# A change to a kernel

A Trainium2 kernel in raw Bass. Each change is traced through the code before it is run; then its result is given, and at the end why.

## The inputs

The reference program's inputs, by name, type and shape:

~~~text
L0_attn_emb: float32 [8, 256, 128]
L0_attn_W1: float32 [128, 128]
L0_attn_W2: float32 [128, 128]
L0_attn_W3: float32 [128, 128]
L0_attn_Wo: float32 [128, 128]
L0_ffn_Wqkv: float32 [6, 128, 3072]
L0_ffn_q_scale: float32 [6, 64]
L0_ffn_k_scale: float32 [6, 64]
L0_ffn_Wo: float32 [6, 1024, 128]
L0_ffn_ln_g: float32 [6, 128]
L0_ffn_ln_b: float32 [6, 128]
L0_ffn_W1: float32 [6, 128, 682]
L0_ffn_b1: float32 [6, 682]
L0_ffn_W2: float32 [6, 341, 128]
L0_ffn_b2: float32 [6, 128]
L0_c: float32 [8, 128]
L0_wmod: float32 [128, 768]
~~~

## The kernel

This version passes the check below. Parts that the changes do not touch are left out, as marked.

~~~python
from contextlib import ExitStack
import concourse.bass as bass
from concourse import mybir
ACT = mybir.ActivationFunctionType
ALU = mybir.AluOpType
AX = mybir.AxisListType
F32 = mybir.dt.float32
BF16 = mybir.dt.bfloat16
F32R = mybir.dt.float32r
P = 128
B, N, E = 8, 256, 128
T = B * N
DEPTH = 6
AH, AD = 8, 16
AG = E // AD
AW = 32
AT = N // AH
H, D = 16, 64
INNER = H * D
W = 32
SPAN = 64
U = N // P
HC = H // 2
VD = D + 1
ON = 66
VW = (H // 2) * (D + 1) + 8
HID = 341
HT = [(0, 128), (128, 128), (256, HID - 256)]
SLOTS = DEPTH * B
LAG = 3
CH = 512
NC = T // CH
# ... lines 33 to 38 stand in the diff
C_END = C_ROPE1 + AG * AT
L_G, L_B, L_B2, L_BA, L_BG, L_END = 0, 1, 2, 4, 7, 10
def build(nc, xT, w1s, w2s, w3T, woT, cT, wmod, wqkv, scales, wo, params, w1, w2, consts, out):
    with ExitStack() as ctx:
        def sb(name, shape, dt=F32):
            return ctx.enter_context(nc.sbuf_tensor(name, shape, dt))
        def sem(name):
            return ctx.enter_context(nc.semaphore(name))
        cst = sb("cst", [P, C_END])
        ident = cst[:, C_ID:C_ID + P]
        mean_w = cst[:, C_MEAN:C_MEAN + P]
        sum2_w = cst[:, C_SUM2:C_SUM2 + P]
        ident_bf = sb("ident_bf", [P, P], BF16)
        mask_bf = sb("mask_bf", [P, 2, 4, SPAN], BF16)
        x1 = sb("x1", [P, T])
        h0 = sb("h0", [P, B * HP])
        h1 = sb("h1", [P, B * HP])
        mod = sb("mod", [P, 6, B])
        gate = sb("gate", [P, 2, B])
# ... lines 58 to 64 left out
        w2_sb = sb("w2_sb", [P, 3, E])
        par = sb("par", [P, L_END])
# ... lines 67 to 78 left out
        f_a1 = sb("f_a1", [P, 2, CH])
        f_a2 = sb("f_a2", [P, CH])
        f_a3 = sb("f_a3", [P, NC, CH])
        f_x, f_c = f_a1[:, 0, 0:N], f_a1[:, 0, N:2 * N]
        f_y, f_r = f_a1[:, 1, 0:N], f_a1[:, 1, N:2 * N]
        f_sq = f_a2[:, 0:N]
        f_ga = f_a3[:, :, :].rearrange("p a b -> p (a b)").rearrange("p (k i t) -> p k i t", k=2, i=4)
        f_g, f_a = f_ga[:, 0, 0:3, :], f_ga[:, 1, 0:3, :]
# ... lines 87 to 108 left out
        ln_xc = take(2048, NC, CH)
        ln_sq = take(4096, NC, CH)
        ln_r = take(6144, NC, CH)
# ... lines 112 to 127 left out
        a_pts = [h[:, 0:2048].rearrange("p (a b c) -> p a b c", a=8, b=2) for h in (h1, h0)]
# ... lines 129 to 134 left out
        ps = ctx.enter_context(nc.psum_tensor("ps", [P, 8, 512], F32))
# ... lines 136 to 145 left out
        f_shifted f_mean f_centred f_squared f_var f_log f_rstd f_normed f_scaled
        f_high f_split w1_high w1_ready
        f_gate_up f_value_up f_gated f_prod f_down f_done
        w_high wq_ready wk_ready wv_ready rope_even rope_odd x_high x_split q_proj k_proj v_proj squared roped
        normed guarded logged inverted rope_added q_scaled k_scaled q_turned k_turned q_copied k_copied v_copied v_moved
        scored maxed centred exped p_turned p_copied attended recip o_normed
        o_turned o_copied projected att_done final_done stored pe_waited pool_waited
        """.split()
        s = {n: sem(n) for n in names}
        x1_c = x1[:, :].rearrange("p (c t) -> p c t", c=NC)
        def ln_mean(pe, c):
            pe.matmul(ps[:, c, :], mean_w, x1_c[:, c, :], start=True, stop=True).then_inc(s["ln_mean"], 1)
        def ln_var(pe, c, k):
            pe.wait_ge(s["ln_squared"], NC * k + c + 1)
            pe.matmul(ps[:, 4 + c, :], mean_w, ln_sq[:, c, :], start=True, stop=True).then_inc(s["ln_var"], 1)
        def ln_centre(dve, c, k):
            dve.wait_ge(s["ln_mean"], NC * k + c + 1)
            dve.tensor_tensor(ln_xc[:, c, :], x1_c[:, c, :], ps[:, c, :], ALU.subtract).then_inc(s["ln_centred"], 1)
        def ln_divide(dve, c, k):
            dve.wait_ge(s["ln_rstd"], NC * k + c + 1)
            dve.wait_ge(s["ln_centred"], NC * k + c + 1)
            dve.tensor_tensor(ln_xc[:, c, :], ln_xc[:, c, :], ln_r[:, c, :], ALU.mult).then_inc(s["ln_normed"], 1)
        def ln_square(act, c, k):
            act.wait_ge(s["ln_centred"], NC * k + c + 1)
            act.activation(ln_sq[:, c, :], ln_xc[:, c, :], ACT.Square).then_inc(s["ln_squared"], 1)
        def ln_inverse(act, c, k):
            act.wait_ge(s["ln_var"], NC * k + c + 1)
            act.activation(ln_r[:, c, :], ps[:, 4 + c, :], ACT.Ln, bias=1e-5).then_inc(s["ln_log"], 1)
            act.wait_ge(s["ln_log"], NC * k + c + 1)
            act.activation(ln_r[:, c, :], ln_r[:, c, :], ACT.Exp, scale=-0.5).then_inc(s["ln_rstd"], 1)
        credited = """
        f_shifted f_mean f_centred f_squared f_var f_log f_rstd f_normed f_scaled
        f_high f_split w1_high w1_ready
        f_gate_up f_value_up f_gated f_prod f_down f_done
        w_high wq_ready wk_ready wv_ready rope_even rope_odd x_high x_split q_proj k_proj v_proj squared roped
        normed guarded logged inverted rope_added q_scaled k_scaled q_turned k_turned q_copied k_copied v_copied v_moved
        scored maxed centred exped p_turned p_copied attended recip o_normed
        o_turned o_copied projected att_done
# ... lines 184 to 187 left out
        def of_sequence(h, f, late=0):
            return h[:, bass.ds((f & (B - 1)) * HP + (1 - late), N)]
        def snap(engine, value):
            return value if isinstance(value, int) else engine.snap(value)
        block = ctx.enter_context(nc.Block())
        @block.sync
        def _(sp):
            sp.dma_start(a_cT, cT).then_inc(s["c_loaded"], 16)
            sp.dma_start(mean_w, consts[:, C_MEAN:C_MEAN + P]).then_inc(s["mean_loaded"], 16)
            sp.dma_start(x1[:, :], xT).then_inc(s["x_loaded"], 16)
# ... lines 198 to 214 left out
            def load_up(layer):
                sp.wait_ge(s["w1_ready"], CREDIT + B * layer)
                sp.dma_start(w1_sb[:, :], w1[layer, :, :]).then_inc(s["w_1_loaded"], 16)
            def load_norm(layer):
                sp.wait_ge(s["f_scaled"], CREDIT + B * layer)
                sp.dma_start(par[:, L_G:L_B2], params[layer, :, L_G:L_B2]).then_inc(s["p_n_loaded"], 16)
            def load_hidden(layer):
                sp.wait_ge(s["f_prod"], CREDIT + 3 * B * layer)
                sp.dma_start(par[:, L_BA:L_END], params[layer, :, L_BA:L_END]).then_inc(s["p_h_loaded"], 16)
            def load_down(layer):
                sp.wait_ge(s["f_down"], CREDIT + B * layer)
                sp.dma_start(w2_sb[:, 0:2, :], w2[layer, 0:256, :].rearrange("(c p) e -> p c e", p=P))\
                  .then_inc(s["w_2_loaded"], 16)
                sp.dma_start(w2_sb[0:HT[2][1], 2, :], w2[layer, 256:HID, :]).then_inc(s["w_2_loaded"], 16)
                sp.wait_ge(s["f_done"], CREDIT + B * layer)
                sp.dma_start(par[:, L_B2:L_BA], params[layer, :, L_B2:L_BA]).then_inc(s["p_o_loaded"], 16)
            def move_v(pair, m):
                n = 2 * pair + m
                moved = CREDIT + 16 * (18 * pair + 10 * m)
                sp.wait_ge(s["v_copied"], CREDIT + n + 1)
# ... lines 235 to 253 left out
            def layer_body(layer, more):
                first = snap(sp, layer * B)
                if more:
                    load_qkv(layer + 1)
                load_up(layer)
                load_out(layer)
                two_steps(snap(sp, first + 1))
                load_norm(layer)
                two_steps(snap(sp, first + 2))
                load_hidden(layer)
                two_steps(snap(sp, first + 3))
                load_down(layer)
                with sp.Fori(LAG, B if more else B - 1) as b:
                    two_steps(sp.snap(first + b + 1))
            load_qkv(0)
            sp.wait_ge(s["zeroed"], 6)
            two_steps(0)
            layer_body(0, True)
# ... lines 272 to 281 stand in the diff
            pool.memset(v_nat[:, :, :, :], 1.0).then_inc(s["zeroed"], 1)
            pool.memset(w1_hi[:, :, :].bitcast(F32), 0.0).then_inc(s["zeroed"], 1)
            pool.memset(w1_lo[:, :, :].bitcast(F32), 0.0).then_inc(s["zeroed"], 1)
            pool.memset(k_t[:, :, :], 0.0).then_inc(s["zeroed"], 1)
            def low(pair, m):
                n = 2 * pair + m
                col = (pair & (B - 1)) * HP + P * m
                pool.wait_ge(s["x_high"], CREDIT + 2 * n + 2)
                pool.tensor_tensor(x_lo[0:64, m, :], h0[0:64, bass.ds(col + 1, P)],
                                   x_hi[0:64, m, :].bitcast(F32), ALU.subtract).then_inc(s["x_split"], 1)
                pool.wait_ge(s["x_split"], CREDIT + 2 * n + 1)
                pool.tensor_tensor(x_lo[64:128, m, :], h0[64:128, bass.ds(col, P)],
                                   x_hi[64:128, m, :].bitcast(F32), ALU.subtract).then_inc(s["x_split"], 1)
                pool.wait_ge(s["x_split"], CREDIT + 2 * n + 2)
            def rotate(pair, m, j):
                n = 2 * pair + m
                pool.wait_ge(s["roped"], CREDIT + 4 * n + 2 * j + 2)
                pool.tensor_tensor(t_cos[:, m, j, :], t_cos[:, m, j, :], t_sin[:, j, :], ALU.add)\
# ... lines 300 to 314 left out
            def split_weights(layer, j):
                pool.wait_ge(s["w_high"], CREDIT + 3 * layer + j + 1)
                w = slice(INNER * j, INNER * j + INNER)
                pool.tensor_tensor(wqkv_lo[:, w], wqkv_sb[:, w], wqkv_hi[:, w].bitcast(F32), ALU.subtract)\
                    .then_inc(s[("wq_ready", "wk_ready", "wv_ready")[j]], 16)
            def split_up(layer):
                pool.wait_ge(s["w1_high"], CREDIT + layer + 1)
                pool.tensor_tensor(w1_lo[:, :, 0:HID], w1_sb[:, :].rearrange("p (k c) -> p k c", k=2),
                                   w1_hi[:, :, 0:HID].bitcast(F32), ALU.subtract).then_inc(s["w1_ready"], B)
            def divide(f):
                pool.wait_ge(s["f_rstd"], CREDIT + f + 1)
                pool.wait_ge(s["f_centred"], CREDIT + f + 1)
                pool.wait_ge(s["f_split"], CREDIT + f)
                pool.tensor_tensor(f_y, f_c, f_r, ALU.mult).then_inc(s["f_normed"], 1)
            def scale_norm(f):
# ... lines 330 to 332 left out
                pool.tensor_scalar(f_y, f_y, par[:, L_G:L_G + 1], par[:, L_B:L_B + 1],
                                   ALU.mult, ALU.add).then_inc(s["f_scaled"], 1)
            def rest(f):
                pool.wait_ge(s["f_high"], CREDIT + f + 1)
                pool.tensor_tensor(f_lo[:, :], f_y, f_hi[:, :].bitcast(F32), ALU.subtract).then_inc(s["f_split"], 1)
# ... lines 338 to 388 left out
            pool.memset(h0[:, :].rearrange("p (b t) -> p b t", b=B)[:, :, 0:1], 0.0).then_inc(s["zeroed"], 1)
# ... lines 390 to 400 left out
            with pool.Fori(0, DEPTH - 1) as layer:
                first = pool.snap(layer * B)
                with pool.Fori(LAG, 6) as b:
                    slot(pool.snap(first + b))
                slot(pool.snap(first + 6), after=6, layer=layer + 1)
                slot(pool.snap(first + 7), after=7, layer=layer + 1)
                with pool.Fori(8, 10) as b:
                    slot(pool.snap(first + b))
                slot(pool.snap(first + 10), after=2, layer=layer + 1)
            with pool.Fori(SLOTS - 5, SLOTS - 2) as g:
                slot(pool.snap(g))
            slot(SLOTS - 2, more=False)
            slot(SLOTS - 1, ahead=False)
            for f in (SLOTS - 2, SLOTS - 1):
# ... lines 415 to 418 left out
        def _(pe):
            pe.wait_ge(s["mean_loaded"], 16)
            pe.wait_ge(s["x_loaded"], 16)
            for c in range(NC):
# ... lines 423 to 425 left out
            for k in range(6):
                mm = pe.matmul(ps[:, 7, B * k:B * k + B], a_wm[:, E * k:E * k + E], a_sil, start=True, stop=True)
            mm.then_inc(s["mod_mm"], 1)
            for c in range(NC):
                if c == NC - 1:
# ... lines 431 to 435 left out
            for u in range(T // P):
                mm = pe.matmul(ps[:, 4 + u // 4, P * (u % 4):][:, 0:P], a_h[:, P * u:P * u + P], a_w3,
                               start=True, stop=True)
            mm.then_inc(s["a_v_mm"], 1)
            for n, w in enumerate((a_w1, a_w2)):
                for g in range(AG):
# ... lines 442 to 444 left out
                    for j in range(4):
                        mm = pe.matmul(ps[32 * j:32 * j + 32, i % 4, :], w[:, g, :],
                                       a_h[:, CH * j:CH * j + CH], start=True, stop=True)
                    mm.then_inc(s["a_proj"], 1)
# ... lines 449 to 458 left out
            def a_scores(i, k, half):
                pe.wait_ge(s["a_staged"], 2 * i + 2)
                pe.wait_ge(s["a_exped"], CREDIT + 8 * i - 4 + 4 * half)
                for q in range(4):
                    j, c = 2 * half + q % 2, q // 2
                    mm = pe.matmul(ps[:, j, N * c:N * c + N], a_qs[32 * j:32 * j + 32, k, c, :],
                                   a_ks[32 * j:32 * j + 32, k, :], start=True, stop=True,
                                   tile_position=(32 * j, 0))
                mm.then_inc(s["a_scored"], 1)
            def turn(bank, c, src):
                width = src.shape[1]
                for t in range(2):
                    r = slice(64 * t, 64 * t + 64)
                    mm = pe.transpose(ps[0:width, bank + t, 64 * c:64 * c + 64], src[r], ident[r, r],
                                      tile_position=(64 * t, 0))
                return mm
            def a_turn(i, half):
# ... lines 476 to 478 left out
                for q in range(4):
                    for kh in range(2):
                        mm = turn(4, 2 * q + kh, a_p[:, 4 * half + q, P * kh:P * kh + P])
                mm.then_inc(s["a_turned"], 1)
            def a_attend(i, k):
                pe.wait_ge(s["a_pt_ready"], CREDIT + 2 * i + 2)
                pe.wait_ge(s["a_v_staged"], i + 1)
                if not (isinstance(i, int) and i == 0):
                    pe.wait_ge(s["a_o_copied"], i)
                for c in range(2):
                    for kh in range(2):
                        for j in range(4):
                            mm = pe.matmul(ps[32 * j:32 * j + 32, 6, P * c:P * c + P], a_vs[:, k, j, kh, :],
                                           a_pts[k][:, 2 * j + c, kh, :], start=(kh == 0), stop=(kh == 1),
                                           tile_position=(0, 32 * j), skip_group_check=True)
                mm.then_inc(s["a_pv"], 1)
            def a_turn_o(i):
                pe.wait_ge(s["a_o_copied"], i + 1)
                pe.wait_ge(s["a_o_ready"], CREDIT + i)
                for c in range(2):
                    mm = pe.transpose(ps[:, 7, P * c:P * c + P], a_of[:, c, :], ident)
                mm.then_inc(s["a_o_turned"], 1)
# ... lines 501 to 523 left out
            def a_out(c):
                for b in (2 * c, 2 * c + 1):
                    for k in range(2):
                        mm = pe.matmul(ps[:, c, N * (b % 2) + P * k:][:, 0:P],
                                       a_o[:, c, k, b % 2, :, :].rearrange("p h d -> p (h d)"), a_wo,
                                       start=True, stop=True)
                mm.then_inc(s["a_out_mm"], 1)
# ... lines 531 to 552 left out
            def k(pair, m, gates=False):
                n = 2 * pair + m
                pe.wait_ge(s["v_copied"], CREDIT + n)
                pe.wait_ge(s["wk_ready"], CREDIT + n + 1)
                if gates:
                    pe.wait_ge(s["f_gated"], CREDIT + 3 * (pair - 1 - LAG) + 1)
# ... lines 559 to 565 left out
            def project_in(m, j, bank):
                for c in range(2):
                    w = slice(INNER * j + 512 * c, INNER * j + 512 * c + 512)
                    pe.matmul(ps[:, bank + c, :], x_lo[:, m, :], wqkv_hi[:, w], start=True, stop=False)
                for c in range(2):
                    w = slice(INNER * j + 512 * c, INNER * j + 512 * c + 512)
                    pe.matmul(ps[:, bank + c, :], x_hi[:, m, :], wqkv_lo[:, w], start=False, stop=False)
                    mm = pe.matmul(ps[:, bank + c, :], x_hi[:, m, :], wqkv_hi[:, w], start=False, stop=True)
                return mm
            def turn_k(pair, m):
                n = 2 * pair + m
                pe.wait_ge(s["k_scaled"], CREDIT + n + 1)
                if m:
                    pe.wait_ge(s["att_done"], CREDIT + pair)
                    pe.wait_ge(s["f_prod"], CREDIT + 3 * (pair - LAG) + 3)
                else:
                    pe.wait_ge(s["f_done"], CREDIT + pair - LAG)
                    pe.wait_ge(s["f_centred"], CREDIT + pair - 1)
                pe.sem_inc(s["pe_waited"], 1)
                for c in range(H // 2):
                    mm = turn(0, c, t_cos[:, m, 1, P * c:P * c + P])
                mm.then_inc(s["k_turned"], 1)
            def turn_q(pair, m):
                n = 2 * pair + m
                pe.wait_ge(s["q_scaled"], CREDIT + n + 1)
                pe.wait_ge(s["o_normed"], CREDIT + 2 * n - 1)
                pe.sem_inc(s["pe_waited"], 1)
                for c in range(H // 2):
                    mm = turn(4, c, t_cos[:, m, 0, P * c:P * c + P])
                mm.then_inc(s["q_turned"], 1)
            def scores(pair, m, g):
# ... lines 597 to 601 left out
                for w in range(2):
                    first = int(m == 0 and w == 0)
                    for c in range(2):
                        r = slice(D * c, D * c + D)
                        pe.matmul(ps[D * w:D * w + D, 4 * g + c, 0:4 * SPAN], ident_bf[r, r],
                                  mask_bf[r, first, :, :].rearrange("p a b -> p (a b)"),
                                  start=True, stop=False, skip_group_check=True, tile_position=(D * c, D * w))
                for hh in range(4):
                    for w in range(4):
                        for c in range(2):
                            r = slice(D * c, D * c + D)
                            mm = pe.matmul(ps[W * w:W * w + W, 4 * g + c, SPAN * hh:SPAN * hh + SPAN],
# ... lines 614 to 617 left out
                mm.then_inc(s["scored"], 1)
            def turn_p(pair, m, g):
                n = 2 * pair + m
                if g == 0:
                    pe.wait_ge(s["centred"], CREDIT + 2 * n + 2)
# ... lines 623 to 626 left out
                for hh in range(4):
                    mm = turn(4, hh, s_sb[:, g, 2 * hh:2 * hh + 2, :].rearrange("p c k -> p (c k)"))
                mm.then_inc(s["p_turned"], 1)
            def attend(pair, m, g, over_q=True):
# ... lines 631 to 639 left out
                for hh in range(4):
                    for w in range(4):
                        for c in range(2):
                            r = slice(D * c, D * c + D)
                            h = 4 * g + hh
                            mm = pe.matmul(ps[W * w:W * w + W, 4 - 2 * g + c, ON * hh:ON * hh + ON],
                                           p_t[r, h, W * w:W * w + W], v_sb[r, m, w, VD * h:VD * h + ON],
                                           start=True, stop=True, skip_group_check=True,
                                           tile_position=(D * c, W * w))
                mm.then_inc(s["attended"], 1)
            def turn_o(pair, m):
                n = 2 * pair + m
                pe.wait_ge(s["o_normed"], CREDIT + 2 * n + 2)
                pe.sem_inc(s["pe_waited"], 1)
                for c in range(H // 2):
                    mm = turn(2, c, o_n[:, P * c:P * c + P])
                mm.then_inc(s["o_turned"], 1)
            def project_out(pair, half):
                if half == 0:
                    pe.wait_ge(s["o_copied"], CREDIT + 2 * pair + 2)
                    pe.wait_ge(s["w_a_loaded"], 16 * layer_of(pair) + 16)
                    pe.wait_ge(s["centred"], CREDIT + 4 * pair + 5 if not isinstance(pair, int) or pair < SLOTS - 1
                               else CREDIT + 4 * pair + 4)
                for c in range(4 * half, 4 * half + 4):
                    mm = pe.matmul(ps[:, 0, 0:N], wo_sb[:, c, :], o_t[:, c, :], start=(c == 0),
# ... lines 665 to 678 stand in the diff
                pe.matmul(out, w1_hi[:, k, w], f_lo[:, :], start=False, stop=False, skip_group_check=True)
                return pe.matmul(out, w1_hi[:, k, w], f_hi[:, :], start=False, stop=True, skip_group_check=True)
# ... lines 681 to 704 stand in the diff
                scores(g, 0, 0)
                scores(g, 0, 1)
                if ahead:
                    q(g + 1, 0)
                if ff:
                    gates_up(g - LAG)
                if out:
                    project_out(g - 1, 0)
                if ahead:
                    k(g + 1, 0, gates=ff)
                turn_p(g, 0, 0)
                if out:
                    project_out(g - 1, 1)
                turn_p(g, 0, 1)
                if ff:
                    values_up(g - LAG)
                attend(g, 0, 0)
                attend(g, 0, 1, over_q=ahead)
                turn_k(g, 1)
                turn_q(g, 1)
                if ahead:
                    v(g + 1, 0)
                turn_o(g, 0)
                scores(g, 1, 0)
                scores(g, 1, 1)
                if ahead:
                    q(g + 1, 1)
                    k(g + 1, 1)
                turn_p(g, 1, 0)
                if ff:
                    down(g - LAG)
                turn_p(g, 1, 1)
                if out:
                    mean(g - 1)
                attend(g, 1, 0)
                attend(g, 1, 1, over_q=ahead)
# ... lines 741 to 746 stand in the diff
                    v(g + 1, 1)
# ... lines 748 to 761 stand in the diff
            pe.wait_ge(s["ln_log"], 2 * NC)
            k(0, 0)
            v(0, 0)
            pe.wait_ge(s["roped"], CREDIT + 2)
            pe.wait_ge(s["squared"], CREDIT + 1)
            q(0, 1)
            k(0, 1)
            turn_k(0, 0)
            turn_q(0, 0)
            v(0, 1)
            slot(0, out=False, ff=False)
            with pe.Fori(1, LAG) as g:
                slot(pe.snap(g), ff=False)
            with pe.Fori(LAG, SLOTS - 1) as g:
                slot(pe.snap(g))
            slot(SLOTS - 1, ahead=False)
# ... lines 778 to 788 stand in the diff
            act.wait_ge(s["c_loaded"], 16)
            act.activation(a_sil, a_cT, ACT.Exp, scale=-1.0).then_inc(s["silu_e"], 1)
            for c in range(NC):
                ln_square(act, c, 0)
            act.wait_ge(s["mod_mm"], 1)
            act.activation(mod[:, :, :].rearrange("p k b -> p (k b)"), ps[:, 7, 0:6 * B], ACT.Copy)\
               .then_inc(s["mod_ready"], 1)
            for c in range(NC):
                ln_inverse(act, c, 0)
            def round_weights(layer, j):
                act.wait_ge(s["w_q_loaded"], 16 * layer + 16)
                act.wait_ge(s[("q_proj", "k_proj", "v_proj")[j]], CREDIT + 16 * layer)
                w = slice(INNER * j, INNER * j + INNER)
                act.activation(wqkv_hi[:, w], wqkv_sb[:, w], ACT.Copy).then_inc(s["w_high"], 1)
            def round_up(layer):
                act.wait_ge(s["w_1_loaded"], 16 * layer + 16)
                act.wait_ge(s["f_value_up"], CREDIT + 2 * B * layer)
                act.activation(w1_hi[:, :, 0:HID], w1_sb[:, :].rearrange("p (k c) -> p k c", k=2), ACT.Copy)\
# ... lines 807 to 821 left out
            def a_exps(i, half):
                act.wait_ge(s["a_negated"], 2 * i + half + 1)
                act.wait_ge(s["a_turned"], CREDIT + 2 * i - 1 + half)
                for q in range(4):
                    k = 4 * half + q
                    act.activation(a_p[:, k, :], ps[:, 2 * half + q // 2, N * (q % 2):][:, 0:N], ACT.Exp,
                                   bias=a_nmax[:, k:k + 1], scale=AH ** -0.5).then_inc(s["a_exped"], 1)
# ... lines 829 to 847 left out
            def high(pair, m):
# ... lines 849 to 851 left out
                act.wait_ge(s["f_done"], CREDIT + pair - (B - 1))
                act.activation(x_hi[0:64, m, :], h0[0:64, bass.ds(col + 1, P)], ACT.Copy).then_inc(s["x_high"], 1)
                act.activation(x_hi[64:128, m, :], h0[64:128, bass.ds(col, P)], ACT.Copy).then_inc(s["x_high"], 1)
# ... lines 855 to 860 left out
            def inverse_norms(pair, m):
                n = 2 * pair + m
                act.wait_ge(s["guarded"], CREDIT + n + 1)
                act.activation(norml[:, :], norm2[:, :], ACT.Ln, scale=2.0 ** 24).then_inc(s["logged"], 1)
# ... lines 865 to 867 left out
                act.activation(rnorm[:, :], norml[:, :], ACT.Exp, scale=-0.5, bias=8.317766166719343)\
# ... lines 869 to 883 left out
            def copy_v(pair, m):
                act.wait_ge(s["v_proj"], CREDIT + 2 * pair + m + 1)
                act.wait_ge(s["v_moved"], CREDIT + 16 * (18 * pair + 8 * m))
                act.activation(v_nat[:, :, :, 0:D].rearrange("p c h d -> p h c d"),
                               pair_of_banks(3).rearrange("p a (h c d) -> p (a h) c d", h=4, c=2),
                               ACT.Copy).then_inc(s["v_copied"], 1)
            def exps(pair, m, g):
                n = 2 * pair + m
                act.wait_ge(s["centred"], CREDIT + 2 * n + g + 1)
# ... lines 893 to 897 left out
                act.wait_ge(s["attended"], CREDIT + 2 * n)
                act.activation(p_t[:, 4 * g:4 * g + 4, :].rearrange("p c (t k) -> p t c k", t=2),
                               pair_of_banks(2)[:, :, 0:4 * SPAN].rearrange("p t (c k) -> p t c k", c=4),
                               ACT.Copy)\
                   .then_inc(s["p_copied"], 1)
            def copy_o(pair, m):
                n = 2 * pair + m
                act.wait_ge(s["o_turned"], CREDIT + n + 1)
                act.wait_ge(s["projected"], CREDIT + pair)
                act.activation(o_t[:, :, P * m:P * m + P].rearrange("p c (t k) -> p t c k", t=2),
                               pair_of_banks(1).rearrange("p t (c k) -> p t c k", c=8), ACT.Copy)\
                   .then_inc(s["o_copied"], 1)
            def shift(f):
                act.wait_ge(s["att_done"], CREDIT + f + 1)
                act.wait_ge(s["f_centred"], CREDIT + f)
                act.activation(f_x[0:64], of_sequence(h1, f)[0:64], ACT.Copy).then_inc(s["f_shifted"], 1)
                act.activation(f_x[64:128], of_sequence(h1, f, 1)[64:128], ACT.Copy).then_inc(s["f_shifted"], 1)
            def square(f):
# ... lines 916 to 945 stand in the diff
                copy_p(g, 0, 0)
                exps(g, 0, 1)
                if ahead:
                    high(g + 1, 1)
                copy_p(g, 0, 1)
                if ahead:
                    square_of(g + 1, 0, 0)
                    square_of(g + 1, 0, 1)
                copy_k(g, 1)
                copy_q(g, 1)
                if out:
                    shift(g - 1)
                copy_o(g, 0)
                if ahead:
                    copy_v(g + 1, 0)
                    inverse_norms(g + 1, 0)
                exps(g, 1, 0)
                if norm:
                    round_norm(g - 2)
# ... lines 965 to 982 left out
                if out:
                    inverse_deviation(g - 1)
# ... lines 985 to 1008 left out
            square_of(0, 1, 0)
            square_of(0, 1, 1)
            copy_k(0, 0)
            copy_q(0, 0)
            copy_v(0, 1)
            inverse_norms(0, 1)
            slot(0, ff=False, norm=False, out=False)
            slot(1, ff=False, norm=False)
            slot(2, ff=False, after=2, layer=0)
            with act.Fori(0, DEPTH - 1) as layer:
                first = act.snap(layer * B)
                with act.Fori(LAG, 6) as b:
                    slot(act.snap(first + b))
                slot(act.snap(first + 6), after=6, layer=layer + 1)
                slot(act.snap(first + 7), after=7, layer=layer + 1)
                with act.Fori(8, 10) as b:
                    slot(act.snap(first + b))
                slot(act.snap(first + 10), after=2, layer=layer + 1)
            with act.Fori(SLOTS - 5, SLOTS - 2) as g:
# ... lines 1028 to 1041 stand in the diff
                dve.sem_inc(s[name], CREDIT)
            dve.wait_ge(s["silu_e"], 1)
            dve.tensor_scalar(a_sil, a_sil, 1.0, None, ALU.add).then_inc(s["silu_1"], 1)
            dve.wait_ge(s["silu_1"], 1)
            dve.reciprocal(a_sil, a_sil).then_inc(s["silu_r"], 1)
            dve.wait_ge(s["silu_r"], 1)
            dve.tensor_tensor(a_sil, a_sil, a_cT, ALU.mult).then_inc(s["silu_ready"], 1)
            dve.wait_ge(s["x_loaded"], 16)
            for c in range(NC):
                ln_centre(dve, c, 0)
            dve.wait_ge(s["mod_ready"], 1)
            for n, k in enumerate((2, 5)):
                dve.tensor_scalar(gate[:, n, :], mod[:, k, :], 0.25, None, ALU.max).then_inc(s["gate_abs"], 1)
                dve.wait_ge(s["gate_abs"], 2 * n + 1)
                dve.scalar_tensor_tensor(gate[:, n, :], mod[:, k, :], -1.0, gate[:, n, :], ALU.mult, ALU.max)\
                   .then_inc(s["gate_abs"], 1)
                dve.tensor_scalar(mod[:, k, :], mod[:, k, :], 0.0, 2.0, ALU.is_ge, ALU.mult)\
                   .then_inc(s["gate_sign"], 1)
            dve.wait_ge(s["gate_sign"], 2)
            dve.wait_ge(s["gate_abs"], 4)
            for n, k in enumerate((2, 5)):
                dve.scalar_tensor_tensor(gate[:, n, :], mod[:, k, :], -1.0, gate[:, n, :], ALU.add, ALU.mult)\
                   .then_inc(s["gate_sign"], 1)
            for k in (1, 4):
                dve.tensor_scalar(mod[:, k, :], mod[:, k, :], 1.0, None, ALU.add).then_inc(s["gate_sign"], 1)
            dve.wait_ge(s["gate_sign"], 6)
            xc = ln_xc.rearrange("p c t -> p (c t)")
            for b in range(B):
# ... lines 1070 to 1072 left out
                dve.tensor_scalar(a_h[:, N * b:N * b + N], xc[:, N * b:N * b + N], mod[:, 1, b:b + 1],
                                  mod[:, 0, b:b + 1], ALU.mult, ALU.add).then_inc(s["ln_scaled"], 1)
# ... lines 1075 to 1081 left out
            for n, dst in enumerate((a_q, a_k)):
                for g in range(AG):
                    i = n * AG + g
                    dve.wait_ge(s["a_proj"], i + 1)
                    dve.tensor_tensor(dst[:, g, :].rearrange("p (i t) -> p i t", t=AT),
                                      ps[:, i % 4, :].rearrange("p (i t) -> p i t", t=AT),
                                      tab[:, g, :].unsqueeze(1).to_broadcast([P, CH // AT, AT]), ALU.mult)\
                       .then_inc(s["a_roped"], 1)
            def a_stage(i, k):
                if not isinstance(i, int) or i >= 2:
# ... lines 1092 to 1145 left out
            def a_residual(c):
                dve.wait_ge(s["a_out_mm"], c + 1)
                for b in (2 * c, 2 * c + 1):
                    dve.scalar_tensor_tensor(x1[:, N * b:N * b + N], ps[:, c, N * (b % 2):][:, 0:N],
                                             gate[:, 0, b:b + 1], x1[:, N * b:N * b + N], ALU.mult, ALU.add)\
                       .then_inc(s["x1_ready"], 1)
            def modulate(c):
                ln_divide(dve, c, 1)
                dve.wait_ge(s["ln_normed"], NC + c + 1)
                for b in (2 * c, 2 * c + 1):
                    dve.tensor_scalar(h0[:, HP * b + 1:HP * b + HP], xc[:, N * b:N * b + N], mod[:, 4, b:b + 1],
                                      mod[:, 3, b:b + 1], ALU.mult, ALU.add).then_inc(s["h0_ready"], 1)
# ... lines 1158 to 1167 left out
            for c in range(1, NC):
# ... lines 1169 to 1184 left out
            def norms(pair, m):
                n = 2 * pair + m
                for j in range(2):
                    dve.wait_ge(s["squared"], CREDIT + 2 * n + 1 + j)
                    dve.wait_ge(s["logged"], CREDIT + n)
                    dve.tensor_reduce(norm2[:, H * j:H * j + H], sq[:, j, :].rearrange("p (h d) -> p h d", h=H),
                                      AX.X, ALU.add).then_inc(s["normed"], 1)
                dve.wait_ge(s["normed"], CREDIT + 2 * n + 2)
                dve.tensor_scalar(norm2[:, :], norm2[:, :], 1e-24, None, ALU.max).then_inc(s["guarded"], 1)
            def centre(pair, m, g):
# ... lines 1195 to 1199 left out
                   .then_inc(s["maxed"], 1)
                dve.wait_ge(s["maxed"], CREDIT + 2 * n + g + 1)
                dve.wait_ge(s["p_turned"], CREDIT + 2 * n)
                dve.tensor_tensor(s_sb[:, g, :, :].rearrange("p (h a) k -> p a h k", a=2), src,
                                  mx.unsqueeze(3).to_broadcast([P, 2, 4, SPAN]), ALU.subtract).then_inc(s["centred"], 1)
            def normalise(pair, m, g):
                n = 2 * pair + m
                dve.wait_ge(s["attended"], CREDIT + 2 * n + g + 1)
                o = pair_of_banks(2 - g)[:, :, 0:4 * ON].rearrange("p a (h k) -> p a h k", h=4)
                rd = rden[:, HC * g:HC * g + HC].rearrange("p (a h) -> p a h", a=2)
                dve.reciprocal(rd, o[:, :, :, D]).then_inc(s["recip"], 1)
                dve.wait_ge(s["recip"], CREDIT + 2 * n + g + 1)
                dve.wait_ge(s["o_turned"], CREDIT + n)
                dve.tensor_tensor(o_n[:, HC * D * g:HC * D * (g + 1)]
                                  .rearrange("p (h a d) -> p a h d", a=2, h=4), o[:, :, :, 0:D],
                                  rd.unsqueeze(3).to_broadcast([P, 2, 4, D]), ALU.mult)\
                   .then_inc(s["o_normed"], 1)
            def residual(pair):
# ... lines 1218 to 1229 stand in the diff
                    size = HT[i][1]
                    if i < 2:
# ... lines 1232 to 1244 stand in the diff
                centre(g, 0, 1)
                if ahead:
                    rope_products(g + 1, 0, 0)
                    rope_products(g + 1, 0, 1)
                if out:
                    residual(g - 1)
                if ff:
                    products(g - LAG)
                normalise(g, 0, 0)
                normalise(g, 0, 1)
                if ahead:
                    norms(g + 1, 0)
                centre(g, 1, 0)
                centre(g, 1, 1)
                if ahead:
                    rope_products(g + 1, 1, 0)
                    rope_products(g + 1, 1, 1)
                if ff:
                    add(g - LAG)
                if out:
                    subtract_mean(g - 1)
                normalise(g, 1, 0)
                normalise(g, 1, 1)
                if ahead:
                    norms(g + 1, 1)
            def final(b):
                dve.wait_ge(s["f_done"], CREDIT + SLOTS - B + b + 1)
                dve.scalar_tensor_tensor(x1[:, N * b:N * b + N], h0[:, HP * b + 1:HP * b + HP], gate[:, 1, b:b + 1],
                                         x1[:, N * b:N * b + N], ALU.mult, ALU.add).then_inc(s["final_done"], 1)
            dve.wait_ge(s["h0_ready"], B)
            dve.wait_ge(s["a_pt_ready"], CREDIT + 4 * AH)
            dve.wait_ge(s["a_pv"], CREDIT + 2 * AH)
            for m in range(U):
                rope_products(0, m, 0)
                rope_products(0, m, 1)
                norms(0, m)
            dve.memset(h1[:, :].rearrange("p (b t) -> p b t", b=B)[:, :, 0:1], 0.0)
            slot(0, out=False, ff=False)
            with dve.Fori(1, LAG) as g:
                slot(dve.snap(g), ff=False)
# ... lines 1285 to 1298 stand in the diff
    c = np.zeros((P, C_END), f)
    c[:, C_ID:C_ID + P] = np.eye(P, dtype=f)
    c[:, C_MEAN:C_MEAN + P] = f(1 / 128)
    i = np.arange(P)
    c[:, C_SUM2:C_SUM2 + P] = (i[:, None] // 32 == i[None] // 32) & (i[:, None] % 16 == i[None] % 16)
    slot = np.arange(SPAN)[None]
    place = (i % W)[:, None]
    for first in range(2):
        seen = (slot >= place) & (slot <= place + W) & (slot >= W * first * (i % D < W)[:, None])
        at = C_MASK + SPAN * first
        c[:, at:at + SPAN] = np.where(seen, f(0), f(NEG))
    half = np.arange(0, D, 2, dtype=f)
    inv = f(1) / f(10000.0) ** (half / f(D))
    t = np.arange(N, dtype=f)
    freqs = (t[:, None] * inv[None]).astype(f)
    base = (half + f(0.4 * D)) / f(1.4 * D)
    power = (t - f(N // 2)) / f(W // 2)
    scale = (base[None] ** power[:, None]).astype(f)
# ... lines 1317 to 1325 left out
    both = np.concatenate([np.cos(fr), np.sin(fr) * sign], -1).reshape(AT, AG, 2 * AD)
# ... lines 1327 to 1367 left out
~~~

## The check

Each version is built for the chip and then run in the instruction-level simulator with its race detector on. The run must end, and the outputs must be finite and agree with the reference within bounds. A version can fail by a data race, a semaphore race, a deadlock, NaN or inf, wrong values, a read of memory that it has not written, or a refusal by the build. The simulator fills memory that was never written with NaN and refuses most reads of bytes that still belong to an earlier tile.

## Change 1, to the kernel above

~~~diff
--- before.py
+++ after.py
@@ -33,6 +33,7 @@
 HP = N + 1
 NEG = -1e30
 CREDIT = 8
+LAST_BANKS = {SLOTS - 3: (7, 6, 1), SLOTS - 2: (4, 5, 2), SLOTS - 1: (7, 6, 1)}
 C_ID, C_MEAN, C_SUM2, C_MASK = 0, 128, 256, 384
 C_ROPE = C_MASK + 2 * SPAN
 C_ROPE1 = C_ROPE + U * 4 * D
@@ -272,10 +273,10 @@
             with sp.Fori(1, DEPTH - 1) as layer:
                 layer_body(layer, True)
             layer_body(DEPTH - 1, False)
-            for c in range(NC):
-                sp.wait_ge(s["final_done"], 2 * c + 2)
-                sp.dma_start(out[:, CH * c:CH * c + CH], x1[:, CH * c:CH * c + CH]).then_inc(s["stored"], 16)
-            sp.wait_ge(s["stored"], 16 * NC)
+            for first, end in ((0, 2), (2, 4), (4, 6), (6, 7), (7, 8)):
+                sp.wait_ge(s["final_done"], end)
+                sp.dma_start(out[:, N * first:N * end], x1[:, N * first:N * end]).then_inc(s["stored"], 16)
+            sp.wait_ge(s["stored"], 16 * 5)
         @block.gpsimd
         def _(pool):
             pool.memset(v_sb[:, :, :, :], 1.0).then_inc(s["a_zeroed"], 1)
@@ -665,14 +666,16 @@
                                    stop=(c == H // 2 - 1), skip_group_check=True)
                 if half:
                     mm.then_inc(s["projected"], 1)
-            def mean(f):
+            def mean(f, bank=1):
                 pe.wait_ge(s["f_shifted"], CREDIT + 2 * f + 2)
-                pe.matmul(ps[:, 1, 0:N], mean_w, f_x, start=True, stop=True).then_inc(s["f_mean"], 1)
+                pe.matmul(ps[:, bank, 0:N], mean_w, f_x, start=True, stop=True).then_inc(s["f_mean"], 1)
             def variance(f):
                 pe.wait_ge(s["f_squared"], CREDIT + f + 1)
-                pe.wait_ge(s["o_normed"], CREDIT + 4 * SLOTS if isinstance(f, int) and f == SLOTS - 1
-                           else CREDIT + 4 * f + 8)
+                pe.wait_ge(s["o_normed"], CREDIT + 4 * f + 8)
                 pe.matmul(ps[:, 2, 0:N], mean_w, f_sq, start=True, stop=True).then_inc(s["f_var"], 1)
+            def last_variance(f):
+                pe.wait_ge(s["f_squared"], CREDIT + f + 1)
+                pe.matmul(ps[:, 3, N:2 * N], mean_w, f_sq, start=True, stop=True).then_inc(s["f_var"], 1)
             def up(out, k, i):
                 w = slice(P * i, P * i + P)
                 pe.matmul(out, w1_lo[:, k, w], f_hi[:, :], start=True, stop=False, skip_group_check=True)
@@ -681,24 +684,33 @@
             def gates_up(f):
                 pe.wait_ge(s["f_split"], CREDIT + f + 1)
                 pe.wait_ge(s["w1_ready"], CREDIT + f + 1)
-                g = f + LAG if not isinstance(f, int) else min(f + LAG, SLOTS - 1)
-                pe.wait_ge(s["v_copied"], CREDIT + 2 * g + 2)
+                pe.wait_ge(s["v_copied"], CREDIT + 2 * (f + LAG) + 2)
                 up(ps[:, 7, 0:N], 1, 2).then_inc(s["f_gate_up"], 1)
-                pe.wait_ge(s["centred"], CREDIT + 4 * g + 1)
+                pe.wait_ge(s["centred"], CREDIT + 4 * (f + LAG) + 1)
                 up(ps[:, 1, 0:N], 1, 0)
                 up(ps[:, 1, N:2 * N], 1, 1).then_inc(s["f_gate_up"], 1)
             def values_up(f):
                 pe.wait_ge(s["f_gated"], CREDIT + 3 * f + 3)
                 up(ps[:, 1, 0:N], 0, 0)
                 up(ps[:, 1, N:2 * N], 0, 1).then_inc(s["f_value_up"], 1)
-                pe.wait_ge(s["att_done"], CREDIT + (f + LAG if not isinstance(f, int) else min(f + LAG, SLOTS)))
+                pe.wait_ge(s["att_done"], CREDIT + f + LAG)
                 up(ps[:, 0, 0:N], 0, 2).then_inc(s["f_value_up"], 1)
-            def down(f):
+            def last_up(f):
+                a, b, c = LAST_BANKS[f]
+                pe.wait_ge(s["f_split"], CREDIT + f + 1)
+                pe.wait_ge(s["w1_ready"], CREDIT + f + 1)
+                up(ps[:, a, 0:N], 1, 2)
+                up(ps[:, a, N:2 * N], 0, 2).then_inc(s["f_gate_up"], 1)
+                up(ps[:, b, 0:N], 1, 0)
+                up(ps[:, b, N:2 * N], 1, 1).then_inc(s["f_gate_up"], 1)
+                up(ps[:, c, 0:N], 0, 0)
+                up(ps[:, c, N:2 * N], 0, 1).then_inc(s["f_value_up"], 2)
+            def down(f, bank=0):
                 pe.wait_ge(s["f_prod"], CREDIT + 3 * f + 3)
                 pe.wait_ge(s["w_2_loaded"], 32 * layer_of(f) + 32)
                 for i in range(3):
                     size = HT[i][1]
-                    mm = pe.matmul(ps[:, 0, 0:N], w2_sb[0:size, i, :], f_a[0:size, i, :],
+                    mm = pe.matmul(ps[:, bank, 0:N], w2_sb[0:size, i, :], f_a[0:size, i, :],
                                    start=(i == 0), stop=(i == 2))
                 mm.then_inc(s["f_down"], 1)
             def slot(g, out=True, ff=True, ahead=True):
@@ -741,6 +753,10 @@
                 if ahead:
                     turn_k(g + 1, 0)
                     turn_q(g + 1, 0)
+                else:
+                    pe.wait_ge(s["v_copied"], CREDIT + 2 * SLOTS)
+                    pe.wait_ge(s["f_centred"], CREDIT + SLOTS - 1)
+                    last_up(SLOTS - 3)
                 if out:
                     variance(g - 1)
                 if ahead:
@@ -748,14 +764,6 @@
                 if out:
                     pe.wait_ge(s["f_log"], CREDIT + g)
                 turn_o(g, 1)
-            def last_down(f):
-                pe.wait_ge(s["f_gated"], CREDIT + 3 * f)
-                pe.wait_ge(s["f_centred"], CREDIT + SLOTS)
-                pe.wait_ge(s["f_prod"], CREDIT + 3 * f)
-                gates_up(f)
-                pe.wait_ge(s["f_done"], CREDIT + f)
-                values_up(f)
-                down(f)
             pe.wait_ge(s["zeroed"], 6)
             pe.wait_ge(s["bf_ready"], 2)
             q(0, 0)
@@ -778,11 +786,15 @@
             pe.wait_ge(s["f_done"], CREDIT + SLOTS - LAG)
             project_out(SLOTS - 1, 0)
             project_out(SLOTS - 1, 1)
-            pe.wait_ge(s["f_centred"], CREDIT + SLOTS - 1)
-            mean(SLOTS - 1)
-            variance(SLOTS - 1)
-            for f in range(SLOTS - LAG, SLOTS):
-                last_down(f)
+            down(SLOTS - 3, 7)
+            pe.wait_ge(s["o_normed"], CREDIT + 4 * SLOTS)
+            last_up(SLOTS - 2)
+            mean(SLOTS - 1, 3)
+            last_variance(SLOTS - 1)
+            down(SLOTS - 2, 4)
+            pe.wait_ge(s["f_done"], CREDIT + SLOTS - 2)
+            last_up(SLOTS - 1)
+            down(SLOTS - 1, 7)
         @block.scalar
         def _(act):
             act.preload_act_table_set("natural_log_exp_and_others")
@@ -916,30 +928,30 @@
                 act.wait_ge(s["f_centred"], CREDIT + f + 1)
                 act.wait_ge(s["f_var"], CREDIT + f)
                 act.activation(f_sq, f_c, ACT.Square).then_inc(s["f_squared"], 1)
-            def inverse_deviation(f):
+            def inverse_deviation(f, var=ps[:, 2, 0:N]):
                 act.wait_ge(s["f_var"], CREDIT + f + 1)
                 act.wait_ge(s["f_normed"], CREDIT + f)
-                act.activation(f_r, ps[:, 2, 0:N], ACT.Ln, bias=1e-5).then_inc(s["f_log"], 1)
+                act.activation(f_r, var, ACT.Ln, bias=1e-5).then_inc(s["f_log"], 1)
                 act.wait_ge(s["f_log"], CREDIT + f + 1)
                 act.activation(f_r, f_r, ACT.Exp, scale=-0.5).then_inc(s["f_rstd"], 1)
             def round_norm(f):
                 act.wait_ge(s["f_scaled"], CREDIT + f + 1)
                 act.wait_ge(s["f_value_up"], CREDIT + 2 * f)
                 act.activation(f_hi[:, :], f_y, ACT.Copy).then_inc(s["f_high"], 1)
-            def gates(f):
-                act.preload_act_table_set("gelu_and_others")
+            def gates(f, gate_2=7, gates_01=1):
                 act.wait_ge(s["p_h_loaded"], 16 * layer_of(f) + 16)
                 act.wait_ge(s["f_prod"], CREDIT + 3 * f)
                 for i in (2, 0, 1):
                     size = HT[i][1]
                     if i != 1:
                         act.wait_ge(s["f_gate_up"], CREDIT + 2 * f + (1 if i == 2 else 2))
-                    act.activation(f_g[0:size, i, :], ps[0:size, 7 if i == 2 else 1, N * (i % 2):][:, 0:N], ACT.Gelu,
-                                   bias=par[0:size, L_BG + i:L_BG + i + 1]).then_inc(s["f_gated"], 1)
-                act.preload_act_table_set("natural_log_exp_and_others")
+                    act.activation(f_g[0:size, i, :], ps[0:size, gate_2 if i == 2 else gates_01, N * (i % 2):][:, 0:N],
+                                   ACT.Gelu, bias=par[0:size, L_BG + i:L_BG + i + 1]).then_inc(s["f_gated"], 1)
             def slot(g, ff=True, norm=True, out=True, ahead=True, more=True, after=None, layer=None):
                 if ff:
+                    act.preload_act_table_set("gelu_and_others")
                     gates(g - LAG)
+                    act.preload_act_table_set("natural_log_exp_and_others")
                 exps(g, 0, 0)
                 if after == 7:
                     round_weights(layer, 2)
@@ -1028,14 +1040,17 @@
                 slot(act.snap(g))
             slot(SLOTS - 2, more=False)
             slot(SLOTS - 1, ahead=False, more=False)
+            act.preload_act_table_set("gelu_and_others")
+            gates(SLOTS - 3, 7, 6)
+            round_norm(SLOTS - 2)
             shift(SLOTS - 1)
             square(SLOTS - 1)
-            inverse_deviation(SLOTS - 1)
-            gates(SLOTS - 3)
-            round_norm(SLOTS - 2)
-            gates(SLOTS - 2)
+            act.preload_act_table_set("natural_log_exp_and_others")
+            inverse_deviation(SLOTS - 1, ps[:, 3, N:2 * N])
+            act.preload_act_table_set("gelu_and_others")
+            gates(SLOTS - 2, 4, 5)
             round_norm(SLOTS - 1)
-            gates(SLOTS - 1)
+            gates(SLOTS - 1, 7, 6)
         @block.vector
         def _(dve):
             for name in credited:
@@ -1218,12 +1233,12 @@
                 dve.wait_ge(s["projected"], CREDIT + pair + 1)
                 dve.tensor_tensor(of_sequence(h1, pair), ps[:, 0, 0:N], of_sequence(h0, pair), ALU.add)\
                    .then_inc(s["att_done"], 1)
-            def subtract_mean(f):
+            def subtract_mean(f, bank=1):
                 dve.wait_ge(s["f_mean"], CREDIT + f + 1)
                 dve.wait_ge(s["f_normed"], CREDIT + f)
                 dve.wait_ge(s["f_squared"], CREDIT + f)
-                dve.tensor_tensor(f_c, f_x, ps[:, 1, 0:N], ALU.subtract).then_inc(s["f_centred"], 1)
-            def products(f):
+                dve.tensor_tensor(f_c, f_x, ps[:, bank, 0:N], ALU.subtract).then_inc(s["f_centred"], 1)
+            def products(f, values_01=ps[:, 1, :], value_2=ps[:, 0, 0:N]):
                 dve.wait_ge(s["f_down"], CREDIT + f)
                 dve.wait_ge(s["p_h_loaded"], 16 * layer_of(f) + 16)
                 for i in range(3):
@@ -1232,13 +1247,14 @@
                         dve.wait_ge(s["f_gated"], CREDIT + 3 * f + i + 2)
                     if i != 1:
                         dve.wait_ge(s["f_value_up"], CREDIT + 2 * f + (1 if i == 0 else 2))
-                    dve.scalar_tensor_tensor(f_a[0:size, i, :], ps[0:size, 0 if i == 2 else 1, N * (i % 2):][:, 0:N],
+                    dve.scalar_tensor_tensor(f_a[0:size, i, :],
+                                             (value_2 if i == 2 else values_01[:, N * i:N * i + N])[0:size],
                                              par[0:size, L_BA + i:L_BA + i + 1], f_g[0:size, i, :],
                                              ALU.add, ALU.mult).then_inc(s["f_prod"], 1)
-            def add(f):
+            def add(f, bank=0):
                 dve.wait_ge(s["f_down"], CREDIT + f + 1)
                 dve.wait_ge(s["p_o_loaded"], 16 * layer_of(f) + 16)
-                dve.scalar_tensor_tensor(of_sequence(h0, f), ps[:, 0, 0:N], par[:, L_B2:L_B2 + 1],
+                dve.scalar_tensor_tensor(of_sequence(h0, f), ps[:, bank, 0:N], par[:, L_B2:L_B2 + 1],
                                          of_sequence(h1, f), ALU.add, ALU.add).then_inc(s["f_done"], 1)
             def slot(g, out=True, ff=True, ahead=True):
                 centre(g, 0, 0)
@@ -1285,14 +1301,22 @@
             with dve.Fori(LAG, SLOTS - 1) as g:
                 slot(dve.snap(g))
             slot(SLOTS - 1, ahead=False)
-            residual(SLOTS - 1)
-            subtract_mean(SLOTS - 1)
+            def last(f):
+                a, b, c = LAST_BANKS[f]
+                products(f, ps[:, c, :], ps[:, a, N:2 * N])
             for b in range(B - LAG):
                 final(b)
-            for b in range(B - LAG, B):
-                products(SLOTS - B + b)
-                add(SLOTS - B + b)
-                final(b)
+            last(SLOTS - 3)
+            residual(SLOTS - 1)
+            add(SLOTS - 3, 7)
+            final(B - 3)
+            subtract_mean(SLOTS - 1, 3)
+            last(SLOTS - 2)
+            add(SLOTS - 2, 4)
+            final(B - 2)
+            last(SLOTS - 1)
+            add(SLOTS - 1, 7)
+            final(B - 1)
 def constants():
     import numpy as np
     f = np.float32
~~~

### Trace

**Step 1. Hunks in order.**
- `LAST_BANKS`: banks (gate/value 2, gates 0/1, values 0/1) for f = 45, 46, 47 (SLOTS = 48).
- SP: four output DMAs become five, on `final_done` 2, 4, 6, 7, 8, with `stored` 80.
- PE `mean` and `down` take a bank. `variance`, `gates_up` and `values_up` lose their clamps. `last_variance` (bank 3, N:2N) and `last_up` are new.
- PE slot 47 runs `last_up(45)` before `variance(46)`. `last_down` goes, and the tail is rewritten.
- ACT: `inverse_deviation` and `gates` take PSUM operands, the table preloads move to the callers, and the tail is reordered.
- DVE: `subtract_mean`, `products` and `add` take banks, and the tail is reordered.

**Step 2. Clamps.** In slot 47, `variance(46)` waits `o_normed` at CREDIT + 4·46 + 8 = CREDIT + 192. `normalise` gives 2 per n over 96 n, which is 192, so this is reachable. `gates_up(44)` waits `v_copied` CREDIT + 96 and `centred` CREDIT + 189, as min(47, 47) did. `values_up(44)` waits `att_done` CREDIT + 47, met by `residual(46)`. No remaining caller passes f above 44 to those two.

**Step 3. Are banks 7, 6 and 1 free for `last_up(45)` in slot 47?**
- Banks 6 and 7 hold V, which `copy_v` reads through `pair_of_banks(3)`; `v_copied` CREDIT + 96 covers all 96 copies.
- Bank 7 also held gate 2 of f = 44, read by ACT. `values_up(44)` has already waited `f_gated` CREDIT + 135.
- Bank 1 held the values of 44, and `down(44)` waited `f_prod` CREDIT + 135. It held scores (47, 1, 0), and `turn_p(47,1,0)` waited `centred` 2n + 2. It held mean 46, and `f_centred` CREDIT + 47 counts `subtract_mean(46)`.

All three banks are free on PE's own waits.

**Step 4. Can those waits in slot 47 form a cycle?** `last_up(45)` needs `f_split` CREDIT + 46, from `rest(45)`, which needs `round_norm(45)`. ACT issues that as `round_norm(g - 2)` in slot 47, printed ahead of `inverse_deviation(46)`. It needs `f_value_up` CREDIT + 90, which `values_up(44)` gives earlier in PE's slot. `f_centred` 47 needs `mean(46)`, earlier on PE, and `f_normed` 46 from `divide(45)`. `inverse_deviation(46)` comes later and needs `variance(46)`, which follows `last_up(45)`. The chain runs forward. The body of Pool's slot is left out; it is unchanged.

**Step 5. Counts.** `last_up` increments `f_gate_up` twice and `f_value_up` once by 2.
- f = 45: both go from 90 to 92.
- f = 46: both reach 94.
- f = 47: both reach 96.

`gates(45)` waits 91 and 92; `products(45)` waits 91 and 92; `round_norm(46)` waits `f_value_up` 92. The jump of 2 rides on the final matmul, so neither value wait passes early. The Trainium skill's PSUM page ("PSUM — Partial Sum Buffer") has an engine-attached update fire on completion, and its TensorE page has matmuls complete in program order.

**Step 6. Two groups in one bank, and collisions.** In bank 7, gate 2 takes 0:N and value 2 takes N:2N. The second `start=True` clears bits, not data, over the bank. The first group has had its last matmul, so nothing is lost. The PSUM page forbids two engines on one bank and quadrant at once. `f_gate_up` fires only after both halves are written, so ACT's read does not meet PE. DVE reads value 2 at i = 2, after waiting `f_gated` 3f + 3 at i = 1, so ACT has left. Bank 6 has ACT alone, and bank 1 has DVE alone.

**Step 7. PE tail, first part.** `f_done` CREDIT + 45 is met by `add(44)`, which frees bank 0 for `project_out(47)`. `down(45, 7)` waits `f_prod` CREDIT + 138: both readers of bank 7 are finished. DVE runs `last(45)` before `residual(47)`. `last(45)` needs only `gates(45)`, first in ACT's tail, and `last_up(45)`, already issued. `residual(47)` then serves `att_done` 48 for `shift(47)`. `add(45, 7)` waits `f_down` CREDIT + 46.

**Step 8. `last_up(46)`, banks 4, 5, 2.** Banks 4 and 5 were read by `normalise(47,1,0)`, bank 2 by `normalise(47,1,1)`; `o_normed` CREDIT + 192 covers both. Bank 2 was then the variance of 46, and `f_log` CREDIT + 47 was waited before `turn_o(47,1)`. The turned output in banks 2 and 3 is read by `copy_o`, and `project_out` waited `o_copied` CREDIT + 96. `f_split` 47 needs `round_norm(46)`, which ACT places before `shift(47)`. It needs `f_scaled` 47, whose rstd came from slot 47, so nothing behind PE's position is needed.

**Step 9. Layer norm of 47 in bank 3.** `mean(47, 3)` waits `f_shifted` CREDIT + 96. `subtract_mean(47, 3)` reads 0:N once `f_mean` is 48, and `f_normed` 47 and `f_squared` 47 protect `f_c`. `last_variance` waits `f_squared` 48, which `square(47)` gives only after `f_centred` 48, so DVE has left bank 3. ACT reads `ps[:, 3, N:2 * N]`, exactly the columns written, on `f_var` 48. `f_sq` is protected by `f_var` 47 and `f_x` by `f_centred` 47.

**Step 10. Crossed waits later?** ACT: `gates(46)` follows `inverse_deviation(47)`, which needs PE's `last_variance`, issued before `down(46, 4)`. DVE: `last(46)` follows `subtract_mean(47)`. PE's `down(46, 4)` needs `f_prod` 141, then `f_done` 46, given earlier by `add(45)`. `last_up(47)` needs `f_split` 48, from `round_norm(47)`, which follows `gates(46)` and waits `f_value_up` 94. No loop forms.

**Step 11. Reuse by `last_up(47)`.** Bank 7 holds the down output of 45, read by `add(45, 7)`; the wait on `f_done` CREDIT + 46 closes it. Banks 6 and 1 were read by `gates(45)` and `products(45)`, covered by `f_prod` 138. `f_hi` is rewritten after `f_value_up` 94, and `f_g` after `f_prod` 141. `f_a` is protected by `f_down` CREDIT + f.

**Step 12. Tables.** `shift` and `square` now run with the Gelu set loaded. The ScalarE page calls copy a filler in every set and says a back-end pass puts a load before each activation that needs one; it does not name Square for this set. Ln and Exp of 47 sit between explicit preloads.

**Step 13. Operands and output.** Each DVE instruction here has at most one PSUM tensor, start partition 0, fp32. The slice `[0:size]` gives 85 rows for i = 2. Each `final(b)` waits `f_done` CREDIT + 40 + b + 1, given by the `add` before it. The five DMAs cover 0:2048 once, each after the `final` of its columns, and the closing wait is 5·16.

**Step 14. Forecast.** No fault has been found. The riskiest new access is `last_up(45)` writing banks 7, 6 and 1 inside slot 47. It is closed by `pe.wait_ge(s["v_copied"], CREDIT + 2 * SLOTS)` and `pe.wait_ge(s["f_centred"], CREDIT + SLOTS - 1)`, with the earlier `f_gated` and `f_prod` waits. Residual doubt lies in the left-out Pool slot and tail. A pass is expected.

Verdict before the run: it passes the check (chance of passing: 88 in 100).

### Result

The version passed the check. It also gave the right result on a Trainium2 chip.

## Why change 1 passed

A near version failed with a data race:

~~~text
PsumBankConflict: PSUM bank conflict (core 0): Activation READ(ps) and the earlier PE WRITE(ps) both use PSUM bank 7, partitions 0-31, and nothing orders them: the earlier instruction is PE instruction #23467 and engine Activation is only synchronized with PE instructions through #23452.
Prior Instruction I-4923 :  PE Matmult out=[dt.float32@ps_set+3840:[[4096, 128], [1, 256]]] in=[dt.float32r@f_hi_set:[[256, 128], [1, 256]], dt.float32r@w1_hi_set+256:[[768, 128], [1, 128]]] start_tensor_calc=False stop_tensor_calc=True tile_size=(128, 128) tile_position=(0, 0)  update:S[f_value_up]++1
[cut]
~~~

From that version to this one:

~~~diff
--- before.py
+++ after.py
@@ -700,10 +700,10 @@
                 pe.wait_ge(s["f_split"], CREDIT + f + 1)
                 pe.wait_ge(s["w1_ready"], CREDIT + f + 1)
-                up(ps[:, a, 0:N], 1, 2).then_inc(s["f_gate_up"], 1)
+                up(ps[:, a, 0:N], 1, 2)
+                up(ps[:, a, N:2 * N], 0, 2).then_inc(s["f_gate_up"], 1)
                 up(ps[:, b, 0:N], 1, 0)
                 up(ps[:, b, N:2 * N], 1, 1).then_inc(s["f_gate_up"], 1)
                 up(ps[:, c, 0:N], 0, 0)
-                up(ps[:, c, N:2 * N], 0, 1).then_inc(s["f_value_up"], 1)
-                up(ps[:, a, N:2 * N], 0, 2).then_inc(s["f_value_up"], 1)
+                up(ps[:, c, N:2 * N], 0, 1).then_inc(s["f_value_up"], 2)
             def down(f, bank=0):
                 pe.wait_ge(s["f_prod"], CREDIT + 3 * f + 3)
~~~

The easiest place to break was the bank `a` that `last_up` fills with two groups: gate 2 in `0:N` and value 2 in `N:2 * N`. ACT reads the gate half after `f_gate_up` CREDIT + 2f + 1, and PE must not still be writing the other half of that bank.

The line that keeps it right is `up(ps[:, a, N:2 * N], 0, 2).then_inc(s["f_gate_up"], 1)`. It puts the first increment on the last matmul into bank `a`, so ACT's wait covers both groups.

In the near version that increment sat on the gate half, and the value half came last, with `update:S[f_value_up]++1`. ACT's gate read did not wait for that. The message names this pair: a PE write at `ps_set+3840`, which is 7·512 + 256, so bank 7 from column 256, and an Activation READ of bank 7. The columns are disjoint, but the conflict goes by bank and partitions. The Trainium skill's PSUM page states the same: two engines on one bank × quadrant at once collide, even at disjoint columns.

Since both value groups are then complete at the `c` matmul, `f_value_up` rises by 2 there. On the read side, `products` takes value 2 only after `f_gated` CREDIT + 3f + 3, so DVE does not meet ACT in bank `a`.

The trace in hindsight. The forecast was right. Step 6 decided it: "`f_gate_up` fires only after both halves are written, so ACT's read does not meet PE" is the very point on which the near version failed.

Step 12 is loose rather than false: it left open whether Square stands in the Gelu set, and the run's right values, on the chip too, show only that Square came out right in this kernel, whether the set holds it or a load was put before it. Steps 4, 9 and 10 lean on Pool's slot and tail, which are left out; the passing run settles that no deadlock follows.

The recounts hold: `o_normed` CREDIT + 192, `f_gate_up` and `f_value_up` reaching CREDIT + 92, 94 and 96, `f_prod` CREDIT + 138 and 141, and `stored` 80.

To carry over. When two matmul groups are packed into one PSUM bank × quadrant for different readers, check that the first reader's semaphore rides on the last matmul into that bank or a later one, or that PE waits until the first reader has finished before it writes the second group, and that the two readers are themselves ordered; disjoint columns do not separate engines.
